# A change to a kernel

A Trainium2 kernel in raw Bass. Each change is traced through the code before it is run; then its result is given, and at the end why.

## The inputs

From the reference program:

~~~python
kernel_name = 'mk_decoder_postln_d2_seqx_r2_49fa31'
~~~

The reference program's inputs, by name, type and shape:

~~~text
x: float32 [2, 2048, 512]
ctx_1024: float32 [2, 77, 512]
L0_attn_A: float32 [512, 16, 16]
L0_attn_Bp: float32 [512, 16]
L0_attn_Cp: float32 [512, 16]
L0_attn_Dp: float32 [512]
L0_attn_Wg: float32 [512, 512]
L0_attn_bg: float32 [512]
L0_attn_gamma: float32 [512]
L0_attn_beta: float32 [512]
L0_xattn_Wk: float32 [512, 512]
L0_xattn_Wv: float32 [512, 512]
L0_xattn_bv: float32 [512]
L0_xattn_Wq: float32 [512, 512]
L0_xattn_bq: float32 [512]
L0_xattn_Wo: float32 [512, 512]
L0_xattn_bo: float32 [512]
L0_ffn_w_gate: float32 [1536, 512]
L0_ffn_w_up: float32 [1536, 512]
L0_ffn_w_down: float32 [512, 1536]
L1_attn_in_proj_w: float32 [2048, 512]
L1_attn_conv_w: float32 [1024, 1, 4]
L1_attn_conv_b: float32 [1024]
L1_attn_x_proj_w: float32 [33, 1024]
L1_attn_dt_proj_w: float32 [1024, 1]
L1_attn_dt_proj_b: float32 [1024]
L1_attn_A_log: float32 [16]
L1_attn_D: float32 [1024]
L1_attn_out_proj_w: float32 [512, 1024]
L1_attn_ln_g: float32 [1024]
L1_attn_ln_b: float32 [1024]
L1_xattn_Wq: float32 [512, 512]
L1_xattn_bq: float32 [512]
L1_xattn_Wk: float32 [512, 512]
L1_xattn_bk: float32 [512]
L1_xattn_Wv: float32 [512, 512]
L1_xattn_bv: float32 [512]
L1_xattn_Wo: float32 [512, 512]
L1_xattn_bo: float32 [512]
L1_ffn_rhs: float32 [512, 512]
~~~

## The kernel

This version passes the check below. Parts that the changes do not touch are left out, as marked.

~~~python
from contextlib import ExitStack
import numpy as np
import concourse.bass as bass
from concourse import mybir
ALU = mybir.AluOpType
ACT = mybir.ActivationFunctionType
AX = mybir.AxisListType
F32 = mybir.dt.float32
BF16 = mybir.dt.bfloat16
B, L, D = 2, 2048, 512
T = B * L
P = 128
# ... lines 13 to 20 left out
GB = 4
# ... lines 22 to 28 left out
        for sem in self.sems:
# ... lines 30 to 35 left out
    def sb(self, name, shape, dt=F32):
        return self.ctx.enter_context(self.nc.sbuf_tensor(f"{self.stage}_{name}", shape, dt))
    def ps(self, name, shape, dt=F32):
        return self.ctx.enter_context(self.nc.psum_tensor(f"{self.stage}_{name}", shape, dt))
    def sem(self, name, free=0):
        self.sems.append(self.nc.alloc_semaphore(name=f"{self.stage}_{name}"))
        if free:
            self.free[self.sems[-1].name] = free
        return self.sems[-1]
def gate_stage(nc, x_t, wg_t, bg, xgp):
    NT = 512
    with ExitStack() as ctx:
        s = Scope(nc, ctx, "gate")
        w = s.sb("w", [P, KD, D])
        bias = s.sb("bias", [P, KD])
# ... lines 51 to 60 left out
        def _(sp):
            sp.dma_start(w[:], wg_t.rearrange("(k p) e -> p k e", p=P)).then_inc(w_in, 16)
            sp.dma_start(bias[:], bg).then_inc(w_in, 16)
# ... lines 64 to 84 left out
        def _(act):
            act.wait_ge(w_in, 33)
            with act.Fori(0, T // NT // 2) as i:
                for u in range(2):
                    act.wait_ge(prod, 1 + i * (2 * KD))
                    for e in range(KD):
                        act.wait_ge(mm, 1 + i * (2 * KD) + (u * KD + e + 1))
                        nc.scalar.activation(g[:, u, e], ps[:, u, e], ACT.Sigmoid,
                                             bias=bias[:, e:e + 1]).then_inc(gated, 1)
# ... lines 94 to 109 left out
def powers_stage(nc, a_pk, b_pk, c_pk, dp_pk, e0, mask, ident, keep, hp_d):
    HB = G // GB
    NS = 4
    with ExitStack() as ctx:
# ... lines 114 to 218 left out
        def _(dve):
            dve.wait_ge(cst, 1 + 16 * 7)
            with dve.Fori(0, HB // NS) as i:
# ... lines 222 to 237 left out
                for u in range(NS):
                    dve.wait_ge(h_mm[u], 1 + i + 1)
                    hb = bass.ds((i * NS + u) * GB, GB)
                    nc.vector.scalar_tensor_tensor(out=h[:, hb], in0=ps1[:, u, :, 64], scalar=e0s[:, 0:1], in1=dp[:, hb],
                                                   op0=ALU.add, op1=ALU.add).then_inc(h_ok[u], 1)
def ssm_stage(nc, xgp, keep, hp_d, mask, ident, ygp):
    HB = G // GB
    with ExitStack() as ctx:
# ... lines 246 to 249 left out
        bd = s.sb("bd", [P, 2, 2, GB, P])
# ... lines 251 to 298 left out
        def _(pool):
            pool.wait_ge(cst, 33)
            with pool.Fori(0, HB // 2) as i:
                for u in range(2):
                    pool.wait_ge(kmm[u], 1 + i * LV)
                    expand(nc.gpsimd, bd[:, u, 1], keep["bk"][:, bass.ds((i * 2 + u) * GB, GB)], msk[:]).then_inc(bdr[u], 1)
                    expand(nc.gpsimd, bd[:, u, 0], keep["pw"][:, 0, bass.ds((i * 2 + u) * GB, GB)], msk[:]).then_inc(bdr[u], 1)
                for l in range(1, LV):
                    for u in range(2):
# ... lines 308 to 311 left out
                        expand(nc.gpsimd, bd[:, u, l % 2], keep["pw"][:, l, bass.ds((i * 2 + u) * GB, GB)], msk[:]).then_inc(bdr[u], 1)
        @block.vector
        def _(dve):
            dve.wait_ge(cst, 33)
            dve.wait_ge(toep, 1 + 16 * TAU)
            with dve.Fori(0, HB // 2) as i:
# ... lines 318 to 321 left out
                for l in range(LV):
                    for u in range(2):
# ... lines 324 to 331 left out
                        nc.vector.tensor_tensor(sv, sv, kv, ALU.add).then_inc(kad[u], 1)
        @block.tensor
        def _(pe):
            pe.wait_ge(cst, 33)
            with pe.Fori(0, HB // 2) as i:
                for u in range(2):
                    pe.wait_ge(bdr[u], 1 + i * (LV + 1) + 1)
                    pe.wait_ge(yev[u], 1 + i)
                    for g in range(GB):
                        last = nc.tensor.transpose(psa[:, u, g, 0:P], bd[:, u, 1, g], idn[:])
# ... lines 342 to 348 left out
                for l in range(LV):
                    for u in range(2):
# ... lines 351 to 355 left out
                        for g in range(GB):
                            sv = S[:, u, g].rearrange("p (b j) -> p b j", b=B)
                            kv = psb[:, u, g].rearrange("p (b j) -> p b j", b=B)
                            last = nc.tensor.matmul(kv[:, :, sh:], bd[:, u, l % 2, g], sv[:, :, 0:NJ - sh], start=True, stop=True)
# ... lines 360 to 369 left out
def context_stage(nc, ctx_t, w, rows, keep, ident):
    with ExitStack() as ctx:
# ... lines 372 to 425 left out
        def _(act):
# ... lines 427 to 429 left out
            for e in range(KD):
                last = nc.scalar.activation(vp[:, e], ps[:, 4 + e, 0:NC], ACT.Identity, bias=bv0[:, e:e + 1])
            last.then_inc(ev, 1)
            act.wait_ge(mm, 4)
            for e in range(KD):
                last = nc.scalar.activation(keep["k1"][:, e], ps[:, e, 0:NC], ACT.Identity, bias=bk1[:, e:e + 1])
# ... lines 436 to 445 left out
class Norms:
# ... lines 447 to 462 left out
    def take_root(self, nc, act, i, eps):
        act.wait_ge(self.aggr, 1 + i * NU + NU)
        nc.scalar.activation(self.sd[:], self.mv[:, :, 1], ACT.Sqrt, bias=eps).then_inc(self.root, 1)
    def apply(self, nc, out, src, u):
        return nc.vector.tensor_scalar(out, src, self.mv[:, u, 0:1], self.rs[:, u:u + 1], ALU.subtract, ALU.mult)
def attn0_stage(nc, ygp, x_d, gamma, beta, bo, ident, keep, x2_d, amax_d):
    SC = float(D) ** -0.5
    with ExitStack() as ctx:
# ... lines 471 to 490 left out
        names = ["cst", "set", "yin0", "yin1", "xin0", "xin1", "ytr", "aok", "agm", "abt", "sum", "x1ok", "xtr", "xte", "sc", "mxo", "nmo",
                 "ex", "rpo", "prn", "ptr", "pte", "vo", "res", "x2ok", "amo", "st", "out", "seen"]
# ... lines 493 to 498 left out
        NB = T // P // NU
# ... lines 500 to 510 left out
        def blocks(eng, front, pair, back):
# ... lines 512 to 516 left out
            back(NB - 1, 1)
# ... lines 518 to 550 left out
        def _(pool):
# ... lines 552 to 555 left out
            with pool.Fori(0, NB) as i:
                for u in range(NU):
# ... lines 558 to 560 left out
                    nc.gpsimd.tensor_tensor(a[:, u], a[:, u], bt[:], ALU.add).then_inc(q["abt"], 1)
        @block.tensor
        def _(pe):
# ... lines 564 to 581 left out
            def scores(m):
                pe.wait_ge(q["ex"], 1 + m * NU)
# ... lines 584 to 608 left out
            def back(m, v):
# ... lines 610 to 612 left out
            blocks(pe, front, pair, back)
        @block.scalar
        def _(act):
# ... lines 616 to 620 left out
            def exps(m):
                act.wait_ge(q["nmo"], 1 + m + 1)
                for u in range(NU):
                    nc.scalar.activation(pr[:, u], sps[:, u * LC:(u + 1) * LC], ACT.Exp, bias=nm[:, u:u + 1], scale=SC, accum_out=sm[:, u:u + 1]).then_inc(q["ex"], 1)
# ... lines 625 to 632 left out
            def pair(n, m, v, more):
                na.take_root(nc, act, n, eps[:])
                copy_x1(m)
                exps(m)
# ... lines 637 to 639 left out
            def back(m, v):
                copy_x1(m)
                exps(m)
                copy_probs(m)
                nd.take_root(nc, act, m, eps[:])
            blocks(act, front, pair, back)
        @block.vector
        def _(dve):
# ... lines 648 to 656 left out
            def add_x(n, v):
                for u in range(NU):
                    dve.wait_ge(q["abt"], 1 + n * NU + u + 1)
                    dve.wait_ge(q[f"xin{v}"], 1 + (n - v) * (NU * 8) + NU * 16)
                    nc.vector.tensor_tensor(a[:, u], a[:, u], x[:, v, u], ALU.add).then_inc(q["sum"], 1)
# ... lines 662 to 673 left out
            def normalise(m):
                dve.wait_ge(q["ex"], 1 + m * NU + NU)
# ... lines 676 to 679 left out
            def add_attention(m, v):
                for u in range(NU):
                    dve.wait_ge(q["vo"], 1 + m * NU + u + 1)
                    nc.vector.tensor_tensor(r2[:, u], big[:, u % 2], x1[:, v, u], ALU.add).then_inc(q["res"], 1)
# ... lines 684 to 707 left out
            def back(m, v):
# ... lines 709 to 712 left out
            blocks(dve, front, pair, back)
# ... lines 714 to 717 left out
TB = 512
def weights_stage(nc, w_up, w_gate, w_down, ident, upT, gateT, downT):
    with ExitStack() as ctx:
        s = Scope(nc, ctx, "wq")
        idn = s.sb("idn", [P, P])
        NB = 2
# ... lines 724 to 742 left out
        def _(dve):
            for n in range(len(tiles)):
# ... lines 745 to 755 left out
                nc.vector.tensor_scalar(w[:, b], w[:, b], MAGIC, MAGIC, ALU.add, ALU.subtract).then_inc(t2, 1)
# ... lines 757 to 770 left out
        def _(act):
            for n, (_, dst, j) in enumerate(tiles):
                for q in range(3):
# ... lines 774 to 776 left out
                    if n < 8:
                        o = dst[:, :, (3 * j + q) * P:(3 * j + q + 1) * P]
                    else:
                        o = dst[:, 4 * q:4 * q + 4, j * P:(j + 1) * P]
# ... lines 781 to 806 left out
def up_gate_stage(nc, scx, x2_d, amx_d, ident, upT, gateT, up_d, gate_d, amu_d, amg_d):
    with ExitStack() as ctx:
# ... lines 809 to 822 left out
        NB = T // TB
# ... lines 824 to 826 left out
        def _(sp):
            xs.load(sp, amx_d)
            sp.dma_start(idn[:], ident).then_inc(cst, 16)
            with sp.Fori(0, NB // 2) as i:
# ... lines 831 to 833 left out
                for v in range(2):
                    for m in range(M):
                        n = v * M + m
                        dst = (up_d, gate_d)[m % 2].rearrange("(h p) t -> h p t", p=P)[m // 2]
                        sp.wait_ge(ev, 1 + i * (2 * M) + n + 1)
                        sp.wait_ge(mxd, 1 + i * (2 * M) + n + 1)
                        sp.dma_start(dst[:, bass.ds((i * 2 + v) * TB, TB)], o[:, n % NO]).then_inc(st[n % NO], 16)
# ... lines 841 to 849 left out
        def _(dve):
            xs.dve_part(nc, dve)
            dve.wait_ge(xs.ok, 2)
            with dve.Fori(0, NB // 2) as i:
                dve.wait_ge(xin, 1 + i * 32 + 32)
                for v in range(2):
                    nc.vector.tensor_scalar(x[:, v], x[:, v], xs.mul, MAGIC, ALU.mult, ALU.add).then_inc(qa, 1)
                    dve.wait_ge(qa, 1 + i * 2 + v + 1)
                    nc.vector.tensor_scalar(x[:, v], x[:, v], MAGIC, None, ALU.subtract).then_inc(qb, 1)
# ... lines 859 to 890 left out
        def _(act):
            act.wait_ge(xs.ok, 2)
            with act.Fori(0, NB // 2) as i:
# ... lines 894 to 898 left out
                for v in range(2):
                    for m in range(M):
# ... lines 901 to 903 left out
                        nc.scalar.activation(o[:, n % NO], ps[:, n % 6], ACT.Copy, scale=xs.s).then_inc(ev, 1)
CW_ = 2048
NT_ = HB_ * T // CW_
def gate_chain_stage(nc, scx, gate_d, amg_d, g2_d, am2_d):
    NB = 4
    with ExitStack() as ctx:
# ... lines 910 to 937 left out
        def _(pool):
            nc.gpsimd.memset(magic[:], -MAGIC).then_inc(mset, 1)
            gs.pool_part(nc, pool)
            with pool.Fori(0, NI) as i:
                for u in range(NB):
                    pool.wait_ge(sg, 1 + i * NB + u + 1)
                    pool.sem_inc(seen)
                    nc.gpsimd.tensor_scalar(z[:, u], z[:, u], 65536.0, MAGIC, ALU.mult, ALU.add).then_inc(b1, 1)
        @block.scalar
        def _(act):
            act.wait_ge(mset, 2)
            with act.Fori(0, NI) as i:
                for u in range(NB):
                    act.wait_ge(a1, 1 + i * NB + u + 1)
                    nc.scalar.activation(g[:, u], g[:, u], ACT.Identity, bias=magic[:]).then_inc(a2, 1)
                    act.wait_ge(a2, 1 + i * NB + u + 1)
                    act.wait_ge(st[u], 1 + i * 16)
                    nc.scalar.activation(z[:, u], g[:, u], ACT.Sigmoid, scale=gs.s).then_inc(sg, 1)
# ... lines 956 to 961 left out
        def _(dve):
            gs.dve_part(nc, dve)
            dve.wait_ge(gs.ok, 2)
            def round_gate(i, u):
                dve.wait_ge(gin[u], 1 + i * 16 + 16)
                nc.vector.tensor_scalar(g[:, u], g[:, u], gs.mul, MAGIC, ALU.mult, ALU.add).then_inc(a1, 1)
            def multiply(i, u):
                dve.wait_ge(b1, 1 + i * NB + u + 1)
                nc.vector.tensor_scalar(z[:, u], z[:, u], MAGIC, 65535.0, ALU.subtract, ALU.min).then_inc(b2, 1)
# ... lines 971 to 981 left out
def product_stage(nc, scx, g2_d, up_d, am2_d, amu_d, o_d, amo_d):
    NB = 4
    with ExitStack() as ctx:
# ... lines 985 to 1016 left out
        def _(pool):
# ... lines 1018 to 1021 left out
            with pool.Fori(0, NI) as i:
                for u in range(NB):
                    pool.wait_ge(zin[u], 1 + i * 16 + 16)
                    pool.sem_inc(seen)
                    nc.gpsimd.tensor_scalar(z[:, u], z[:, u], us.mul, MAGIC, ALU.mult, ALU.add).then_inc(b1, 1)
        @block.scalar
        def _(act):
            act.wait_ge(mset, 2)
            def unmagic(i, u):
                act.wait_ge(a1, 1 + i * NB + u + 1)
                nc.scalar.activation(g[:, u], g[:, u], ACT.Identity, bias=magic[:]).then_inc(a2, 1)
# ... lines 1033 to 1045 left out
        def _(dve):
# ... lines 1047 to 1051 left out
            def round_gate(i, u):
                dve.wait_ge(gin[u], 1 + i * 16 + 16)
                nc.vector.tensor_scalar(g[:, u], g[:, u], s2.mul, MAGIC, ALU.mult, ALU.add).then_inc(a1, 1)
            def multiply(i, u):
                dve.wait_ge(a2, 1 + i * NB + u + 1)
                dve.wait_ge(b1, 1 + i * NB + u + 1)
                nc.vector.scalar_tensor_tensor(out=z[:, u], in0=z[:, u], scalar=MAGIC, in1=g[:, u], op0=ALU.subtract, op1=ALU.mult).then_inc(pr, 1)
# ... lines 1059 to 1067 left out
def down_stage(nc, scx, o_d, amo_d, downT, x2_d, x3_d):
    with ExitStack() as ctx:
# ... lines 1070 to 1103 left out
        def _(dve):
# ... lines 1105 to 1108 left out
            def round_o(n, v):
                dve.wait_ge(oin, 1 + n * 16 + 16)
                nc.vector.tensor_scalar(o[:, v], o[:, v], os_.mul, MAGIC, ALU.mult, ALU.add).then_inc(a1, 1)
                dve.wait_ge(a1, 1 + n + 1)
                nc.vector.tensor_scalar(o[:, v], o[:, v], MAGIC, None, ALU.subtract).then_inc(a2, 1)
            def finish(n, v):
                dve.wait_ge(xin, 1 + n * 16 + 16)
                for u in range(NU):
                    dve.wait_ge(mm, 1 + 2 * NU + n * NU + u + 1)
                    nc.vector.scalar_tensor_tensor(out=x[:, u], in0=ps[:, v, u], scalar=os_.s, in1=x[:, u], op0=ALU.mult, op1=ALU.add).then_inc(res, 1)
# ... lines 1119 to 1144 left out
        @block.scalar
        def _(act):
            act.wait_ge(st0, 2)
            with act.Fori(0, NI) as i:
                nn.take_root(nc, act, i, eps[:])
                act.wait_ge(yok, 1 + i * NU + NU)
                act.dma_start(yr[bass.ds(i, 1)].rearrange("n p a d -> (n p) a d"), y[:]).then_inc(st, 16)
            act.wait_ge(st, 1 + NI * 16)
def dram(nc, name, shape, dt=F32):
    return nc.dram_tensor(name, shape, dt, kind="Internal").ap()
def ffn_layer(nc, w_up, w_gate, w_down, ident, x2_d, amx_d, x3_d):
    with ExitStack() as ctx:
        s = Scope(nc, ctx, "ffn")
        scx = s.sb("scx", [P, 10])
        upT, gateT, downT = s.sb("upT", [P, KD, HID]), s.sb("gateT", [P, KD, HID]), s.sb("downT", [P, HB_, D])
        up_d, gate_d, g2_d, o_d = [dram(nc, f"ffn_{n}", [HID, T]) for n in ("up_d", "gate_d", "g2_d", "o_d")]
        amu, amg = [dram(nc, f"ffn_{n}", [P, T // TB, HB_]) for n in ("amu", "amg")]
        am2, amo = [dram(nc, f"ffn_{n}", [P, NT_]) for n in ("am2", "amo")]
        weights_stage(nc, w_up, w_gate, w_down, ident, upT, gateT, downT)
        up_gate_stage(nc, scx, x2_d, amx_d, ident, upT, gateT, up_d, gate_d, amu, amg)
        amu, amg = [a.rearrange("p n h -> p (n h)") for a in (amu, amg)]
        gate_chain_stage(nc, scx, gate_d, amg, g2_d, am2)
        product_stage(nc, scx, g2_d, up_d, am2, amu, o_d, amo)
        down_stage(nc, scx, o_d, amo, downT, x2_d, x3_d)
DI = 1024
CB = DI // P
NS = 16
NX = 2 * NS + 1
def inner_stage(nc, x3_d, ident, win_t, conv_w, conv_b, xp_t, dtw, dtb, a_log, sel_b, keepA, viol, u_d, dt_d, w_d, xd_d, xt_d):
    NB = T // TB
    with ExitStack() as ctx:
        s = Scope(nc, ctx, "in")
        idn = s.sb("idn", [P, P])
        win = s.sb("win", [P, KD, DI])
        cw, cb = s.sb("cw", [P, CB, 4]), s.sb("cb", [P, CB])
        xp = s.sb("xp", [P, CB, NX])
        wd, bd = s.sb("wd", [P, CB]), s.sb("bd", [P, CB])
        isb = s.sb("isb", [NX, P])
        one = s.sb("one", [1, P])
        al = s.sb("al", [P, NS])
        x = s.sb("x", [P, 4, D])
        xt = s.sb("xt", [P, KD, TB])
# ... lines 1187 to 1193 stand in the diff
        q3, r3 = s.sb("q3", [P, 3]), s.sb("r3", [P, 3])
        um, vb, eb, hb_ = s.sb("um", [P, CB]), s.sb("vb", [P, 2, CB]), s.sb("eb", [P, CB]), s.sb("hb", [P, 2, CB])
        slow, fast = s.sb("slow", [P, 1]), s.sb("fast", [P, 1])
        ps = s.ps("ps", [P, 2, TB])
        ac = s.ps("ac", [P, 2, TB])
# ... lines 1199 to 1209 stand in the diff
        xt_v = xt_d.rearrange("(k p) t -> p k t", p=P)
        u_v = u_d.rearrange("(c p) t -> p c t", p=P)
        RG = KD + CB
        LB = 3
        @block.sync
        def _(sp):
            sp.dma_start(idn[:], ident).then_inc(idl, 16)
            sp.dma_start(x[:], xr[0]).then_inc(xin, 16)
# ... lines 1218 to 1252 stand in the diff
            pe.wait_ge(ones, 2)
            def transposes(n):
                pe.wait_ge(xin, 1 + n * 16 + 16)
                for k in range(KD):
                    r = n * RG + k
                    pe.wait_ge(rev, 1 + max(r - 1, 0))
                    for a in range(4):
                        last = nc.tensor.transpose(ps[:, r % 2, a * P:(a + 1) * P], x[:, a, k * P:(k + 1) * P], idn[:])
                    last.then_inc(rmm, 1)
                pe.wait_ge(rev, 1 + n * RG + KD)
            def project(n, c):
                r = n * RG + KD + c
                pe.wait_ge(rev, 1 + r - 1)
                for k in range(KD):
                    last = nc.tensor.matmul(ps[:, r % 2], win[:, k, c * P:(c + 1) * P], xt[:, k], start=(k == 0), stop=(k == KD - 1))
                last.then_inc(rmm, 1)
            def x_proj(m):
                pe.wait_ge(uok, 1 + m * CB + CB)
                pe.wait_ge(rl, 1 + m * CB)
                pe.wait_ge(ab, 1 + m * CB)
                for c in range(CB):
                    last = nc.tensor.matmul(px[0:NX], xp[:, c], u[:, m % 2, c], start=(c == 0), stop=(c == CB - 1))
                last.then_inc(xdm, 1)
            def spread_dt(m):
                pe.wait_ge(xde, 1 + m + 1)
                nc.tensor.matmul(px[:], one[:], xd[0:1], start=True, stop=True).then_inc(pdm, 1)
            for n in range(NB + 1):
                m = n - 1
                if n < NB:
                    transposes(n)
                    if n == 0:
                        pe.wait_ge(cst, 1 + 8 * 16)
                    project(n, 0)
                if m >= 0:
                    x_proj(m)
                if n < NB:
                    project(n, 1)
                if m >= 0:
                    spread_dt(m)
                if n < NB:
                    for c in range(2, CB):
                        project(n, c)
        @block.scalar
        def _(act):
            def copy_xt(n):
                act.wait_ge(xts, 1 + n * 16)
                for k in range(KD):
                    r = n * RG + k
                    act.wait_ge(rmm, 1 + r + 1)
                    nc.scalar.copy(xt[:, k], ps[:, r % 2]).then_inc(rev, 1)
            def copy_xi(n, c):
                r = n * RG + KD + c
                act.wait_ge(rmm, 1 + r + 1)
                act.wait_ge(cv, 1 + max(n - 1, 0) * CB + (c + 1 if n else 0))
                if n + 1 < NB and n + 1 != NB // B:
                    nc.scalar.copy(xi[:, (n + 1) % 2, c, 0:3], ps[:, r % 2, TB - 3:TB]).then_inc(halo, 1)
                elif n + 1 < NB:
                    act.sem_inc(halo)
                nc.scalar.copy(xi[:, n % 2, c, 3:], ps[:, r % 2]).then_inc(rev, 1)
            def copy_xd(m):
                act.wait_ge(xdm, 1 + m + 1)
                act.wait_ge(xst, 1 + m * 16)
                act.wait_ge(xr_, 1 + 2 * m)
                act.wait_ge(pdm, 1 + m)
                nc.scalar.copy(xd[:], px[0:NX]).then_inc(xde, 1)
            def exps(m, cs):
                act.wait_ge(pdm, 1 + m + 1)
                for c in cs:
# ... lines 1321 to 1328 stand in the diff
            def logs(m, cs):
                for c in cs:
# ... lines 1331 to 1337 stand in the diff
                    if c == 0 and n > 1:
                        act.wait_ge(ust[n % 2], 1 + n // 2 * 16)
                        act.wait_ge(xdm, 1 + n - 1)
# ... lines 1341 to 1366 stand in the diff
                    act.wait_ge(bl, 2)
                    nc.scalar.activation(vb[:, 1], eb[:], ACT.Ln, bias=1.0).then_inc(bl, 1)
        @block.gpsimd
        def _(pool):
            nc.gpsimd.memset(one[:], 1.0).then_inc(ones, 1)
# ... lines 1372 to 1405 stand in the diff
            nc.vector.tensor_scalar(al[:], al[:], 5.0, None, ALU.min).then_inc(nok, 1)
            nc.vector.memset(xi[:, 0, :, 0:3], 0.0).then_inc(halo, CB)
            dve.wait_ge(ak, 2)
            nc.vector.tensor_scalar(keepA[:], al[:], -1.0, None, ALU.mult).then_inc(nok, 1)
            dve.wait_ge(nok, 3)
            nc.vector.tensor_reduce(slow[:], keepA[:], AX.X, ALU.max).then_inc(nok, 1)
            nc.vector.tensor_reduce(fast[:], keepA[:], AX.X, ALU.min).then_inc(nok, 1)
            def conv(n, c):
                i = n * CB + c
                dve.wait_ge(rev, 1 + n * RG + KD + c + 1)
                dve.wait_ge(cv, 1 + max(i - 1, 0))
                dve.wait_ge(halo, 1 + n * CB + c + 1)
                a = ac[:, c % 2]
                nc.vector.tensor_scalar(a, xi[:, n % 2, c, 3:], cw[:, c, 3:4], cb[:, c:c + 1], ALU.mult, ALU.add).then_inc(cvc, 1)
                for k in range(3):
                    dve.wait_ge(cvc, 1 + 3 * i + k + 1)
                    if k == 2:
                        dve.wait_ge(uok, 1 + (i - CB + 1 if n else 0))
                    o = nc.vector.scalar_tensor_tensor(out=a if k < 2 else acc[:, c], in0=xi[:, n % 2, c, k:k + TB], scalar=cw[:, c, k:k + 1], in1=a,
                                                       op0=ALU.mult, op1=ALU.add)
                    o.then_inc(cvc if k < 2 else cv, 1)
            def extremes(m):
                dve.wait_ge(xde, 1 + m + 1)
                nc.vector.tensor_reduce(xmx[:, m:m + 1], xd[:], AX.X, ALU.max).then_inc(xr_, 1)
                nc.vector.tensor_reduce(xmn[:, m:m + 1], xd[:], AX.X, ALU.min).then_inc(xr_, 1)
            def largest_u(m, h):
                cs = slice(h * (CB // 2), (h + 1) * (CB // 2))
                dve.wait_ge(uok, 1 + m * CB + CB)
                nc.vector.tensor_reduce(mxu[:, m, cs], u[:, m % 2, cs], AX.X, ALU.max, apply_absolute_value=True).then_inc(umd, 1)
            def dts(m, cs):
                for c in cs:
# ... lines 1437 to 1447 stand in the diff
                dve.wait_ge(bq, 2)
                nc.vector.tensor_reduce(q3[0:1, 0:1], xmx[0:1], AX.X, ALU.max).then_inc(bq, 1)
                nc.vector.tensor_scalar(xmn[:], xmn[:], -1.0, None, ALU.mult).then_inc(bv, 1)
                dve.wait_ge(bv, 2)
                nc.vector.tensor_reduce(q3[0:1, 1:2], xmn[0:1], AX.X, ALU.max).then_inc(bq, 1)
                nc.vector.tensor_tensor(xmx[:], xmx[:], xmn[:], ALU.max).then_inc(bv, 1)
                nc.vector.tensor_reduce(um[:], mxu[:].rearrange("p n c -> p c n"), AX.X, ALU.max).then_inc(bv, 1)
                dve.wait_ge(bv, 4)
                nc.vector.tensor_scalar(xmx[:], xmx[:], isb[:, 0:1], None, ALU.mult).then_inc(ak, 1)
                dve.wait_ge(ak, 3)
                nc.vector.tensor_reduce(q3[0:NX, 2:3], xmx[:], AX.X, ALU.max).then_inc(bq, 1)
            def bounds():
                dve.wait_ge(br, 4)
                nc.vector.tensor_scalar(vb[:, 0], wd[:], r3[:, 0:1], None, ALU.mult).then_inc(ak, 1)
                nc.vector.tensor_scalar(vb[:, 1], wd[:], r3[:, 1:2], -1.0, ALU.mult, ALU.mult).then_inc(ak, 1)
                dve.wait_ge(ak, 5)
                nc.vector.tensor_tensor(vb[:, 0], vb[:, 0], vb[:, 1], ALU.max).then_inc(ak, 1)
                dve.wait_ge(ak, 6)
                nc.vector.tensor_tensor(vb[:, 0], vb[:, 0], bd[:], ALU.add).then_inc(bv, 1)
                nc.vector.tensor_scalar(slow[:], slow[:], -1.0, 1e-30, ALU.mult, ALU.max).then_inc(nok, 1)
                dve.wait_ge(nok, 6)
                nc.vector.reciprocal(slow[:], slow[:]).then_inc(nok, 1)
                dve.wait_ge(nok, 7)
                dve.wait_ge(bl, 3)
                nc.vector.tensor_scalar(eb[:], vb[:, 1], 1.00001, 1e-4, ALU.mult, ALU.max).then_inc(ak, 1)
                dve.wait_ge(ak, 7)
                nc.vector.tensor_scalar(eb[:], eb[:], 10.0, None, ALU.min).then_inc(ak, 1)
                dve.wait_ge(ak, 8)
                nc.vector.scalar_tensor_tensor(out=hb_[:, 0], in0=eb[:], scalar=slow[:, 0:1], in1=um[:], op0=ALU.add, op1=ALU.mult).then_inc(ak, 1)
                nc.vector.tensor_tensor(hb_[:, 1], eb[:], um[:], ALU.mult).then_inc(ak, 1)
                dve.wait_ge(ak, 10)
                nc.vector.tensor_reduce(viol[:, 0:2], hb_[:], AX.X, ALU.max).then_inc(ak, 1)
                dve.wait_ge(ak, 11)
                nc.vector.tensor_scalar(viol[:, 0:1], viol[:, 0:1], r3[:, 2:3], 99.9, ALU.mult, ALU.is_gt).then_inc(ak, 1)
                nc.vector.tensor_scalar(viol[:, 1:2], viol[:, 1:2], r3[:, 2:3], 9.99, ALU.mult, ALU.is_gt).then_inc(ak, 1)
# ... lines 1483 to 1513 stand in the diff
            bounds()
I32 = mybir.dt.int32
EXP_LOW = 2.0611536224385579e-09
TC = 1024
def scan_stage(nc, keepA, viol, ident, win_t, dt_d, w_d, xd_d, xt_d, y_d, z_d):
    NCH = T // TC
    CPB = NCH // B
    NU_ = NCH * CB * NS
    CU = CB * NS
    RX, RZ = 4, 4
    with ExitStack() as ctx:
        s = Scope(nc, ctx, "sc")
        idn = s.sb("idn", [P, P])
        Bm, Cm = s.sb("Bm", [P, NS, TC]), s.sb("Cm", [P, NS, TC])
        dt, w = s.sb("dt", [P, 2, TC]), s.sb("w", [P, 2, TC])
        X = s.sb("X", [P, RX, TC])
        Z = s.sb("Z", [P, RZ, TC])
        H = s.sb("H", [P, TC])
        xz, wz, zo = s.sb("xz", [P, KD, TB]), s.sb("wz", [P, KD, P]), s.sb("zo", [P, TB])
        yo = s.sb("yo", [P, TC])
        hc = s.sb("hc", [P, CU])
        tmp = s.sb("tmp", [P, 1])
        fl, fa, fi = s.sb("fl", [P, 1]), s.sb("fa", [P, 1]), s.sb("fi", [P, 1], I32)
        A = s.ps("A", [P, 2, TC])
        yp = s.ps("yp", [P, TC])
        zp = s.ps("zp", [P, 2, TB])
        cst, f1, f2, f3, ex, db, sn, cd, yev, yst, zm, zev, zst, seen = [
            s.sem(n) for n in ("cst", "f1", "f2", "f3", "ex", "db", "sn", "cd", "yev", "yst", "zm", "zev", "zst", "seen")]
        cp, mm, hcs = s.sem("cp", free=2), s.sem("mm", free=RZ), s.sem("hcs", free=8)
        bc = [s.sem(f"bc{n}") for n in range(NS)]
        din = [s.sem(f"din{n}") for n in range(2)]
        xin, wzi = [[s.sem(f"{n}{q}") for q in range(KD)] for n in ("xin", "wzi")]
        s.start()
        block = ctx.enter_context(nc.Block())
        def place(k):
            i, c, n = k // CU, k // NS % CB, k % NS
            return i, c, n
        def on_pool(n):
            return n % 4 == 3
        def pooled(k):
            return k // 4
# ... lines 1555 to 1560 left out
        def _(sp):
            sp.dma_start(idn[:], ident).then_inc(cst, 16)
            def load_dt_w(j):
                i, c = divmod(j, CB)
                cols = slice(i * TC, (i + 1) * TC)
                sp.dma_start(dt[:, j % 2], dt_d[c * P:(c + 1) * P, cols]).then_inc(din[j % 2], 16)
                sp.dma_start(w[:, j % 2], w_d[c * P:(c + 1) * P, cols]).then_inc(din[j % 2], 16)
            def load_b_c(i, n):
                cols = slice(i * TC, (i + 1) * TC)
                sp.dma_start(Bm[:, n], xd_d[1 + n:2 + n, cols].partition_broadcast(P)).then_inc(bc[n], 16)
                sp.dma_start(Cm[:, n], xd_d[1 + NS + n:2 + NS + n, cols].partition_broadcast(P)).then_inc(bc[n], 16)
# ... lines 1572 to 1583 left out
            for k in range(NU_):
                i, c, n = place(k)
                j, t, q = k // NS, k // UZ, k // 2 % KD
                if n == 0 and j and j + 1 < NCH * CB:
                    sp.wait_ge(ex, 1 + j * NS)
# ... lines 1589 to 1630 left out
        def _(act):
            def decay(k):
# ... lines 1633 to 1637 left out
                nc.scalar.activation(A[:, k % 2], dt[:, j % 2], ACT.Exp, scale=keepA[:, n:n + 1]).then_inc(ex, 1)
# ... lines 1639 to 1695 left out
        def _(dve):
# ... lines 1697 to 1702 left out
            with dve.If(flag == 0):
                for k in range(NU_):
# ... lines 1705 to 1707 left out
                    dve.wait_ge(ex, 1 + k + 1)
# ... lines 1709 to 1714 left out
                    nc.vector.tensor_tensor_scan(h if on_pool(n) else a, a, X[:, k % RX], 0.0 if first else hc[:, k % CU:k % CU + 1], ALU.mult, ALU.add).then_inc(sn, 1)
# ... lines 1716 to 1720 left out
            with dve.If(flag == 1):
                with dve.Fori(0, B) as b:
                    for r in range(CPB):
                        with dve.Fori(0, CB) as c:
                            for n in range(NS):
# ... lines 1726 to 1729 left out
                                dve.wait_ge(ex, 1 + k + 1)
# ... lines 1731 to 1743 left out
                                else:
                                    nc.vector.scalar_tensor_tensor(out=tmp[:], in0=a[:, 0:1], scalar=hc[:, bass.ds(c * NS + n, 1)], in1=x[:, 0:1], op0=ALU.mult, op1=ALU.add)
                                    dve.drain()
                                    nc.vector.tensor_scalar(h[:, 0:1], tmp[:], 100.0, -100.0, ALU.min, ALU.max)
                                with dve.Fori(1, TC) as t:
                                    dve.drain()
                                    nc.vector.scalar_tensor_tensor(out=tmp[:], in0=a[:, bass.ds(t, 1)], scalar=h[:, bass.ds(t - 1, 1)], in1=x[:, bass.ds(t, 1)], op0=ALU.mult, op1=ALU.add)
# ... lines 1751 to 1759 left out
def outer_stage(nc, ln_g, ln_b, skip, wout_t, y_d, u_d, z_d, x3_d, x4_d):
    with ExitStack() as ctx:
# ... lines 1762 to 1778 left out
        NB = T // TB
# ... lines 1780 to 1782 left out
        def blocks(eng, front, pair, back):
# ... lines 1784 to 1788 left out
            back(NB - 1, 1)
        @block.sync
        def _(sp):
# ... lines 1792 to 1827 left out
            def back(m, v):
                load_x(m)
                store(m)
            blocks(sp, front, pair, back)
# ... lines 1832 to 1876 left out
        def _(act):
            act.wait_ge(q["cst"], 1 + 16 * 6)
            def front(n, v):
# ... lines 1880 to 1886 left out
                nc.scalar.activation(rt[:, 0], pm[:, 1], ACT.Sqrt, bias=eps[:]).then_inc(q["sd"], 1)
                for c in range(CB):
                    act.wait_ge(q["nr"], 1 + n * CB + c + 1)
                    nc.scalar.activation(y[:, v, c], y[:, v, c], ACT.Identity, bias=bc[:, c:c + 1], scale=gc[:, c:c + 1]).then_inc(q["gb"], 1)
# ... lines 1891 to 1895 left out
        def _(dve):
            def centre(n, v):
                dve.wait_ge(q["mm"], 1 + n + 1)
                nc.vector.tensor_tensor(y[:, v], y[:, v], pm[:, 0].unsqueeze(1).broadcast_to([P, CB, TB]), ALU.subtract).then_inc(q["ctr"], 1)
            def scale_skip(n, v):
# ... lines 1901 to 1907 left out
                for c in range(CB):
                    dve.wait_ge(q["gb"], 1 + n * CB + c + 1)
                    nc.vector.scalar_tensor_tensor(out=y[:, v, c], in0=u[:, c], scalar=dc[:, c:c + 1], in1=y[:, v, c], op0=ALU.mult, op1=ALU.add).then_inc(q["du"], 1)
            def residual(m, tiles):
                dve.wait_ge(q["xin"], 1 + m * 16 + 16)
                for a in tiles:
                    dve.wait_ge(q["om"], 1 + m * NU + a + 1)
                    nc.vector.tensor_tensor(x[:, a], po[:, a], x[:, a], ALU.add).then_inc(q["res"], 1)
# ... lines 1916 to 1932 left out
            def back(m, v):
                residual(m, range(NU))
                norm(m)
            blocks(dve, front, pair, back)
NH, HD = 16, 32
HB4 = P // HD
def final_stage(nc, x4_d, ident, wq, bq, wo_, bo, rhs_t, keep, out_d):
    SC = 1.0 / float(np.sqrt(np.float32(HD)))
    HK = HB4 * LC
    with ExitStack() as ctx:
# ... lines 1943 to 1965 left out
        names = ("cst", "set", "zero", "keys", "w1", "w2", "w4", "w5", "wt", "wte", "xin", "xtr", "xte", "qm", "qe", "sc", "mxo", "sub", "ex", "smo",
                 "rpo", "prn", "ptr", "pte", "vals", "pv", "ate", "om", "res", "x5ok", "la", "lb", "lc", "qa", "qk", "qtr", "qte",
# ... lines 1968 to 1971 left out
        NB = T // TB
# ... lines 1973 to 1979 left out
        def blocks(front, pair, back, eng):
# ... lines 1981 to 1985 left out
            back(NB - 1, 1)
# ... lines 1987 to 2023 left out
        def _(pe):
# ... lines 2025 to 2115 left out
            def back(m, v):
# ... lines 2117 to 2119 left out
            blocks(front, pair, back, pe)
        @block.scalar
        def _(act):
# ... lines 2123 to 2127 left out
            def queries(n):
# ... lines 2129 to 2131 left out
                for e in range(KD):
                    act.wait_ge(q["qm"], 1 + n * KD + e + 1)
                    nc.scalar.activation(qt[:, e], big[:, e], ACT.Identity, bias=bqs[:, e:e + 1]).then_inc(q["qe"], 1)
            def exps(n, a):
                act.wait_ge(q["sub"], 1 + n * (NU * KD) + a * KD + KD)
                nc.scalar.activation(pr[:, a % 2], pr[:, a % 2], ACT.Exp, scale=SC).then_inc(q["ex"], 1)
# ... lines 2138 to 2153 left out
            def pair(n, m, v, more):
                exps(n, 0)
                exps(n, 1)
                turned(n, 0)
                turned(n, 1)
                exps(n, 2)
                exps(n, 3)
# ... lines 2161 to 2173 left out
            def back(m, v):
# ... lines 2175 to 2177 left out
            blocks(front, pair, back, act)
        @block.vector
        def _(dve):
            dve.wait_ge(q["cst"], 1 + 16 * 6)
            nc.vector.tensor_reduce(rs_[:], q5[:], AX.X, ALU.max, apply_absolute_value=True).then_inc(q["w1"], 1)
            dve.wait_ge(q["w1"], 2)
            nc.vector.tensor_scalar(rs_[:], rs_[:], 1e-12, 1.0 / 127.0, ALU.max, ALU.mult).then_inc(q["w1"], 1)
            dve.wait_ge(q["w1"], 3)
            nc.vector.reciprocal(ri[:], rs_[:]).then_inc(q["w1"], 1)
            dve.wait_ge(q["w1"], 4)
            for e in range(KD):
                nc.vector.tensor_scalar(q5[:, e], q5[:, e], ri[:, e:e + 1], MAGIC, ALU.mult, ALU.add).then_inc(q["w2"], 1)
            dve.wait_ge(q["w2"], 1 + KD)
            nc.vector.tensor_scalar(q5[:], q5[:], MAGIC, None, ALU.subtract).then_inc(q["w5"], 1)
# ... lines 2192 to 2195 left out
            for g in range(HB4):
                rows = slice(g * HD, (g + 1) * HD)
# ... lines 2198 to 2200 left out
            def less_max(n, a):
# ... lines 2202 to 2208 left out
                for j in range(KD):
                    nc.vector.tensor_tensor(pv[:, j], sv[:, j], m4[:, j].unsqueeze(2).broadcast_to([P, HB4, LC]), ALU.subtract).then_inc(q["sub"], 1)
            def sums(n, a):
                dve.wait_ge(q["ex"], 1 + n * NU + a + 1)
                nc.vector.tensor_reduce(sm[:, a % 2], pr[:, a % 2], AX.X, ALU.add).then_inc(q["smo"], 1)
                dve.wait_ge(q["smo"], 1 + n * NU + a + 1)
                nc.vector.reciprocal(rp[:, a % 2], sm[:, a % 2]).then_inc(q["rpo"], 1)
            def residual(m, v):
                for a in range(NU):
                    dve.wait_ge(q["om"], 1 + m * NU + a + 1)
                    nc.vector.tensor_tensor(r5[:, a], big[:, a], x[:, v, a], ALU.add).then_inc(q["res"], 1)
            def norm_round(m):
# ... lines 2221 to 2231 left out
                nc.vector.tensor_scalar(ls[:], lm[:], 1e-12, 1.0 / 127.0, ALU.max, ALU.mult).then_inc(q["lb"], 1)
                dve.wait_ge(q["lb"], 1 + m + 1)
                nc.vector.reciprocal(li[:], ls[:]).then_inc(q["lc"], 1)
                dve.wait_ge(q["lc"], 1 + m + 1)
                for a in range(NU):
                    nc.vector.tensor_scalar(q5[:, a], x5[:, a], li[:, a:a + 1], MAGIC, ALU.mult, ALU.add).then_inc(q["qa"], 1)
                for a in range(NU):
                    dve.wait_ge(q["qa"], 1 + m * NU + a + 1)
                    nc.vector.tensor_scalar(q5[:, a], q5[:, a], MAGIC, None, ALU.subtract).then_inc(q["qk"], 1)
            def finish(m):
# ... lines 2242 to 2244 left out
                for a in range(NU):
                    dve.wait_ge(q["ia"], 1 + m * NU + a + 1)
                    nc.vector.tensor_tensor(q5[:, a], q5[:, a], x5[:, a], ALU.add).then_inc(q["ib"], 1)
# ... lines 2248 to 2267 left out
            def back(m, v):
# ... lines 2269 to 2271 left out
            blocks(lambda n, v: pair(n, None, v, True), pair, back, dve)
def build(nc, x_d, x_t, ctx_t, w, ident, mask, e0, sel, out_d):
    with ExitStack() as ctx:
        sb = lambda n, sh: ctx.enter_context(nc.sbuf_tensor("keep_" + n, sh, F32))
# ... lines 2276 to 2341 left out
~~~

## The check

Each version is built for the chip and then run in the instruction-level simulator with its race detector on. The run must end, and the outputs must be finite and agree with the reference within bounds. A version can fail by a data race, a semaphore race, a deadlock, NaN or inf, wrong values, a read of memory that it has not written, or a refusal by the build. The simulator fills memory that was never written with NaN and refuses most reads of bytes that still belong to an earlier tile. The race detector takes semaphore waits and drains, with what follows from them, as order. Queue order serves between TensorE's matmuls and transposes, except in the row-tile case below; on another engine it does not order a compute instruction's write after an earlier compute instruction's read, whatever the distance. It also counts as data races, when nothing orders them, two engines on one PSUM bank and 32-partition quadrant, reads included; two matmuls from different row tiles of one tiling mode into one bank and quadrant; and two Pool instructions in which different Q7 cores both read or both write the same 16 partitions, the cores being counted from each operand's start partition. A wait on an engine's compute instruction covers its earlier compute instructions. Most reads of SBUF or PSUM bytes last written under another tensor's name are refused, padding included.

## Change 1, to the kernel above

~~~diff
--- before.py
+++ after.py
@@ -1187,7 +1187,8 @@
         xi = s.sb("xi", [P, 2, CB, TB + 3])
         acc = s.sb("acc", [P, CB, TB])
         u = s.sb("u", [P, 2, CB, TB])
-        E, Wm, V, Wp = [s.sb(n, [P, CB, TB]) for n in ("E", "Wm", "V", "Wp")]
+        E = s.sb("E", [P, CB, TB])
+        Wm, V = s.sb("Wm", [P, 2, CB, TB]), s.sb("V", [P, 2, CB, TB])
         xd = s.sb("xd", [NX, TB])
         mxu = s.sb("mxu", [P, NB, CB])
         xmx, xmn = s.sb("xmx", [NX, NB]), s.sb("xmn", [NX, NB])
@@ -1199,11 +1200,11 @@
         px = s.ps("px", [P, TB])
         lb = s.ps("lb", [P, 3, TB])
         cst, idl, ones, xin, rmm, rev, xic, cvc, cv, halo = [s.sem(n) for n in ("cst", "idl", "ones", "xin", "rmm", "rev", "xic", "cvc", "cv", "halo")]
-        uok, xdm, xde, pdm, ab, rl, ex, w1, r0, pt1 = [s.sem(n) for n in ("uok", "xdm", "xde", "pdm", "ab", "rl", "ex", "w1", "r0", "pt1")]
+        uok, xdm, xde, pdm, ab, rl, ex, p1, w1, r0, pt1 = [s.sem(n) for n in ("uok", "xdm", "xde", "pdm", "ab", "rl", "ex", "p1", "w1", "r0", "pt1")]
         ln, ds, dtk, wk, xr_, umd, xst, xts = [s.sem(n) for n in ("ln", "ds", "dtk", "wk", "xr", "umd", "xst", "xts")]
         ust = [s.sem("ust0"), s.sem("ust1")]
         nok, ak, bq, br, bv, bl, hz = [s.sem(n) for n in ("nok", "ak", "bq", "br", "bv", "bl", "hz")]
-        dst, wst = [[s.sem(f"{n}{c}") for c in range(CB)] for n in ("dst", "wst")]
+        dst, wst = [[[s.sem(f"{n}{v}{c}") for c in range(CB)] for v in range(2)] for n in ("dst", "wst")]
         s.start()
         block = ctx.enter_context(nc.Block())
         xr = x3_d.rearrange("(n a p) d -> n p a d", a=4, p=P)
@@ -1218,35 +1219,35 @@
             for t, v in ((win, win_t.rearrange("(k p) e -> p k e", p=P)[:, :, 0:DI]), (cw, conv_w), (cb, conv_b), (xp, xp_t), (wd, dtw),
                          (bd, dtb), (al, a_log), (isb, sel_b)):
                 sp.dma_start(t[:], v).then_inc(cst, 16)
-            for n in range(NB + 1):
-                m = n - 1
-                cols, back = slice(n * TB, (n + 1) * TB), slice(m * TB, (m + 1) * TB)
+            for n in range(NB + 2):
+                m, l = n - 1, n - 2
+                cols, back, last = [slice(i * TB, (i + 1) * TB) for i in (n, m, l)]
                 if n < NB:
                     sp.wait_ge(rev, 1 + n * RG + KD)
                     sp.dma_start(xt_v[:, :, cols], xt[:]).then_inc(xts, 16)
                     if n + 1 < NB:
                         sp.wait_ge(rmm, 1 + n * RG + KD)
                         sp.dma_start(x[:], xr[n + 1]).then_inc(xin, 16)
-                if m >= 0:
+                if 0 <= m < NB:
+                    sp.wait_ge(uok, 1 + m * CB + CB)
+                    sp.dma_start(u_v[:, :, back], u[:, m % 2]).then_inc(ust[m % 2], 16)
                     sp.wait_ge(xde, 1 + m + 1)
                     sp.dma_start(xd_d[:, back], xd[:]).then_inc(xst, 16)
+                if l >= 0:
                     for c in range(CB):
-                        sp.wait_ge(dtk, 1 + m * CB + c + 1)
-                        sp.dma_start(dt_d[c * P:(c + 1) * P, back], Wm[:, c]).then_inc(dst[c], 16)
-                if n < NB:
-                    sp.wait_ge(uok, 1 + n * CB + CB)
-                    sp.dma_start(u_v[:, :, cols], u[:, n % 2]).then_inc(ust[n % 2], 16)
-                if m >= 0:
+                        sp.wait_ge(dtk, 1 + l * CB + c + 1)
+                        sp.dma_start(dt_d[c * P:(c + 1) * P, last], Wm[:, l % 2, c]).then_inc(dst[l % 2][c], 16)
                     for c in range(CB):
-                        sp.wait_ge(wk, 1 + m * CB + c + 1)
-                        sp.dma_start(w_d[c * P:(c + 1) * P, back], Wp[:, c]).then_inc(wst[c], 16)
+                        sp.wait_ge(wk, 1 + l * CB + c + 1)
+                        sp.dma_start(w_d[c * P:(c + 1) * P, last], V[:, l % 2, c]).then_inc(wst[l % 2][c], 16)
             for t in (xst, xts):
                 sp.wait_ge(t, 1 + NB * 16)
             for t in ust:
                 sp.wait_ge(t, 1 + NB // 2 * 16)
             for c in range(CB):
-                sp.wait_ge(dst[c], 1 + NB * 16)
-                sp.wait_ge(wst[c], 1 + NB * 16)
+                for v in range(2):
+                    sp.wait_ge(dst[v][c], 1 + NB // 2 * 16)
+                    sp.wait_ge(wst[v][c], 1 + NB // 2 * 16)
         @block.tensor
         def _(pe):
             pe.wait_ge(idl, 17)
@@ -1321,8 +1322,8 @@
                     act.wait_ge(pt1, 1 + max(m - 1, 0) * CB + (c + 1 if m else 0))
                     nc.scalar.activation(E[:, c], px[:], ACT.Abs, scale=wd[:, c:c + 1], bias=bd[:, c:c + 1]).then_inc(ab, 1)
                 for c in cs:
-                    act.wait_ge(ds, 1 + max(m - 1, 0) * CB + (c + 1 if m else 0))
-                    nc.scalar.activation(V[:, c], px[:], ACT.Relu, scale=wd[:, c:c + 1], bias=bd[:, c:c + 1]).then_inc(rl, 1)
+                    act.wait_ge(wst[m % 2][c], 1 + m // 2 * 16)
+                    nc.scalar.activation(V[:, m % 2, c], px[:], ACT.Relu, scale=wd[:, c:c + 1], bias=bd[:, c:c + 1]).then_inc(rl, 1)
                 for c in cs:
                     act.wait_ge(ab, 1 + m * CB + c + 1)
                     nc.scalar.activation(E[:, c], E[:, c], ACT.Exp, scale=-1.0).then_inc(ex, 1)
@@ -1331,7 +1332,7 @@
                     i = m * CB + c
                     act.wait_ge(w1, 1 + i + 1)
                     act.wait_ge(dtk, 1 + max(i - LB + 1, 0))
-                    nc.scalar.activation(lb[:, i % LB], Wm[:, c], ACT.Ln, bias=1.0).then_inc(ln, 1)
+                    nc.scalar.activation(lb[:, i % LB], Wm[:, m % 2, c], ACT.Ln, bias=1.0).then_inc(ln, 1)
             def silus(n):
                 for c in range(CB):
                     act.wait_ge(cv, 1 + n * CB + c + 1)
@@ -1341,26 +1342,28 @@
                         act.wait_ge(wk, 1 + (n - 1) * CB)
                         act.wait_ge(umd, 1 + (n - 1) * 2)
                     nc.scalar.activation(u[:, n % 2, c], acc[:, c], ACT.Silu).then_inc(uok, 1)
-            for n in range(NB + 1):
-                m = n - 1
+            for n in range(NB + 2):
+                m, l = n - 1, n - 2
                 if n < NB:
                     copy_xt(n)
                 if n == 0:
                     act.wait_ge(nok, 2)
                     nc.scalar.activation(al[:], al[:], ACT.Exp).then_inc(ak, 1)
-                if m >= 0:
+                if 0 <= m < NB:
                     silus(m)
                 if n < NB:
                     copy_xi(n, 0)
-                if m >= 0:
+                if l >= 0:
+                    logs(l, (0, 1, 2, 3))
+                if 0 <= m < NB:
                     copy_xd(m)
                 for c in range(1, CB):
                     if n < NB:
                         copy_xi(n, c)
-                    if m >= 0 and c <= 4:
-                        exps(m, (2 * c - 2, 2 * c - 1))
-                    if m >= 0 and c >= 5:
-                        logs(m, ((0, 1, 2), (3, 4, 5), (6, 7))[c - 5])
+                    if l >= 0 and c in (1, 2):
+                        logs(l, (2 * c + 2, 2 * c + 3))
+                    if 0 <= m < NB and c in (3, 4, 5, 6):
+                        exps(m, (2 * c - 6, 2 * c - 5))
                 if n == NB:
                     act.wait_ge(bv, 5)
                     nc.scalar.activation(eb[:], vb[:, 0], ACT.Exp).then_inc(bl, 1)
@@ -1372,34 +1375,42 @@
             nc.gpsimd.memset(q3[:], -3.0e38).then_inc(bq, 1)
             def one_plus(m, c):
                 pool.wait_ge(ex, 1 + m * CB + c + 1)
-                pool.wait_ge(dst[c], 1 + m * 16)
-                pool.wait_ge(wk, 1 + max(m - 1, 0) * CB + (c + 1 if m else 0))
-                nc.gpsimd.tensor_scalar(Wm[:, c], E[:, c], 1.0, -1.0, ALU.add, ALU.add).then_inc(w1, 1)
+                pool.wait_ge(dst[m % 2][c], 1 + m // 2 * 16)
+                pool.wait_ge(wk, 1 + max(m - 2, 0) * CB + (c + 1 if m > 1 else 0))
+                nc.gpsimd.tensor_scalar(Wm[:, m % 2, c], E[:, c], 1.0, 1.0, ALU.mult, ALU.add).then_inc(p1, 1)
+            def less_one(m, c):
+                pool.wait_ge(p1, 1 + m * CB + c + 1)
+                nc.gpsimd.tensor_scalar(Wm[:, m % 2, c], Wm[:, m % 2, c], 1.0, -1.0, ALU.mult, ALU.add).then_inc(w1, 1)
             def lost(m, c):
                 pool.wait_ge(w1, 1 + m * CB + c + 1)
-                nc.gpsimd.tensor_tensor(E[:, c], E[:, c], Wm[:, c], ALU.subtract).then_inc(r0, 1)
+                nc.gpsimd.tensor_tensor(E[:, c], E[:, c], Wm[:, m % 2, c], ALU.subtract).then_inc(r0, 1)
             def relu_plus(m, c):
                 pool.wait_ge(r0, 1 + m * CB + c + 1)
                 pool.wait_ge(rl, 1 + m * CB + c + 1)
-                nc.gpsimd.tensor_tensor(V[:, c], V[:, c], E[:, c], ALU.add).then_inc(pt1, 1)
-            for n in range(1, NB + 1):
-                m = n - 1
-                for c in range(3):
-                    one_plus(m, c)
-                for c in range(CB):
-                    if c + 3 < CB:
-                        one_plus(m, c + 3)
-                    lost(m, c)
-                    relu_plus(m, c)
-                if n == NB:
+                nc.gpsimd.tensor_tensor(V[:, m % 2, c], V[:, m % 2, c], E[:, c], ALU.add).then_inc(pt1, 1)
+            def times_u(l, c):
+                pool.wait_ge(dtk, 1 + l * CB + c + 1)
+                pool.wait_ge(uok, 1 + l * CB + c + 1)
+                nc.gpsimd.tensor_tensor(V[:, l % 2, c], Wm[:, l % 2, c], u[:, l % 2, c], ALU.mult).then_inc(wk, 1)
+            for n in range(1, NB + 2):
+                m, l = n - 1, n - 2
+                if l >= 0:
+                    for c in range(CB):
+                        times_u(l, c)
+                if m < NB:
+                    for c in range(CB):
+                        one_plus(m, c)
+                        if c:
+                            lost(m, c - 1)
+                        less_one(m, c)
+                        if c:
+                            relu_plus(m, c - 1)
+                    lost(m, CB - 1)
+                    relu_plus(m, CB - 1)
+                if m == NB - 1:
                     pool.wait_ge(bq, 5)
                     for j in range(3):
                         nc.gpsimd.partition_all_reduce(r3[:, j:j + 1], q3[:, j:j + 1], P, bass.bass_isa.ReduceOp.max).then_inc(br, 1)
-                for c in range(CB):
-                    pool.wait_ge(dtk, 1 + m * CB + c + 1)
-                    pool.wait_ge(uok, 1 + m * CB + c + 1)
-                    pool.wait_ge(wst[c], 1 + m * 16)
-                    nc.gpsimd.tensor_tensor(Wp[:, c], Wm[:, c], u[:, m % 2, c], ALU.mult).then_inc(wk, 1)
         @block.vector
         def _(dve):
             dve.wait_ge(cst, 1 + 8 * 16)
@@ -1437,11 +1448,11 @@
                     i = m * CB + c
                     dve.wait_ge(ln, 1 + i + 1)
                     dve.wait_ge(pt1, 1 + i + 1)
-                    nc.vector.tensor_tensor(lb[:, i % LB], lb[:, i % LB], V[:, c], ALU.add).then_inc(ds, 1)
+                    nc.vector.tensor_tensor(lb[:, i % LB], lb[:, i % LB], V[:, m % 2, c], ALU.add).then_inc(ds, 1)
                 for c in cs:
                     i = m * CB + c
                     dve.wait_ge(ds, 1 + i + 1)
-                    nc.vector.tensor_scalar(Wm[:, c], lb[:, i % LB], 1e-4, 10.0, ALU.max, ALU.min).then_inc(dtk, 1)
+                    nc.vector.tensor_scalar(Wm[:, m % 2, c], lb[:, i % LB], 1e-4, 10.0, ALU.max, ALU.min).then_inc(dtk, 1)
             def gather_bounds():
                 dve.wait_ge(xr_, 1 + 2 * NB)
                 dve.wait_ge(umd, 1 + 2 * NB)
@@ -1483,31 +1494,26 @@
                 nc.vector.tensor_scalar(viol[:, 2:3], fast[:], -1.999, None, ALU.is_lt).then_inc(ak, 1)
                 dve.wait_ge(ak, 14)
             for n in range(NB):
-                m = n - 1
-                if n > 1:
-                    dts(n - 2, (5, 6, 7))
+                m, l = n - 1, n - 2
                 if n == NB // B:
                     dve.wait_ge(cv, 1 + n * CB)
                     nc.vector.memset(xi[:, n % 2, :, 0:3], 0.0).then_inc(hz, 1)
                     dve.wait_ge(hz, 2)
                 for c in range(CB):
                     conv(n, c)
-                    if m >= 0:
+                    if l >= 0 and c in (0, 1, 2):
+                        dts(l, ((0, 1), (4, 5), (6, 7))[c])
                         if c == 0:
-                            largest_u(m, 0)
-                            largest_u(m, 1)
-                        if c == 1:
-                            extremes(m)
-                        if c == 5:
-                            dts(m, (0, 1))
-                        if c == 6:
-                            dts(m, (2, 3))
-                        if c == 7:
-                            dts(m, (4,))
-            dts(NB - 2, (5, 6, 7))
-            extremes(NB - 1)
+                            dts(l, (2, 3))
+                    if m >= 0 and c in (3, 4):
+                        largest_u(m, c - 3)
+                    if m >= 0 and c == 5:
+                        extremes(m)
+            for c in range(0, CB, 2):
+                dts(NB - 2, (c, c + 1))
             largest_u(NB - 1, 0)
             largest_u(NB - 1, 1)
+            extremes(NB - 1)
             gather_bounds()
             for c in range(CB):
                 dts(NB - 1, (c,))
~~~

### Trace

1. The diff, in order.
   - Buffers: `Wp` goes; `Wm` and `V` become `[P, 2, CB, TB]`; `E` is unchanged.
   - Semaphores: `p1` is new; `dst` and `wst` go from 8 to 16 each, indexed [block parity][c].
   - SP: the loop runs `NB + 2` trips with `l = n - 2`; the u store moves to block m, the dt and w stores to block l, and w is stored from `V`.
   - ACT `exps` and `logs` take parity slots. The relu now waits on `wst` in place of `ds`.
   - ACT main loop: `NB + 2` trips, `logs` on block l, `exps` and `silus` on block m.
   - Pool: `one_plus` is split into two instructions, `times_u` writes `V`, and the loop is reordered.
   - DVE: `dts` takes block l inside the loop; the tail becomes dts(6), `largest_u`, `extremes`, `gather_bounds`, dts(7).

2. Does the space hold? The printed tensors of `inner_stage` sum as follows. idn 512, win 16384, cw/cb 160, xp 1056, wd/bd 64, isb and one 1024, al 64, x and xt 16384, xi 32960, acc 16384, u 32768, E 16384, Wm and V 65536, xd 2048, small ones 544. The total is 202272 bytes. The passing `scan_stage` sums to about 201744 bytes beside the same kept tensors, 528 bytes less. About 208 KiB is usable, which is 212992 bytes. The kept tensors are left out, so the exact total cannot be formed; the near-equal scan stage gives no sign of a refusal. PSUM stays at 2 + 2 + 1 + 3 = 8 banks.

3. Can Pool overwrite `Wm` too early? For m = 2, c = 0, `one_plus` waits `dst[0][0]` at 17, which is the store of block 0. It also waits `wk` at 1 + 0 + 1 = 2, which is `times_u(0, 0)`, the last reader on Pool. The Ln read precedes `ds`, then `dtk`, then that `wk`. Both kinds of reader are ordered.

4. Can the relu overwrite `V` too early? For m = 2 it waits `wst[0][c]` at 17. That store waited on `wk` of block 0, which follows `dtk`, which follows the DVE add that read `V`. For m = 0 and m = 1 the value required is 1, and the slot is fresh. `E` is still guarded by `pt1` of block m - 1. This closes by the chain.

5. Is the new Pool split ordered? `less_one` waits `p1`, `lost` waits `w1`, and `relu_plus` waits `r0` and `rl`. Each semaphore counts m * CB + c + 1 in issue order: c rises by one per trip, with `lost(c-1)` issued after `one_plus(c)` but before `less_one(c)`. Every read after write on Pool has its wait. The operands are SBUF only, which is legal, as the Trainium skill says that GpSimd cannot touch PSUM.

6. Is `u` still safe, with `times_u` now one trip later? `silus(n)` at c == 0 waits `wk` at 1 + (n - 1) * 8, which covers blocks 0 to n - 2, and slot n % 2 was last used by block n - 2. `ust` at 1 + n // 2 * 16 covers the store. For n = 2: `wk` >= 9 and `ust[0]` >= 17. That holds.

7. Do the middle trips advance? Take n = 4, m = 3, l = 2.
   - ACT runs `copy_xt(4)`, `silus(3)`, `copy_xi(4, 0)`, then logs(2, 0..3). The log of c = 3 is i = 19 and waits `dtk` at 1 + 17 = 18, which is block 2, c = 0.
   - DVE reaches dts(2, (0, 1)) right after conv(4, 0), which needs only `copy_xi(4, 0)`.
   - logs(2, (4, 5)) follows `copy_xi(4, 1)`, and DVE asks for it after conv(4, 1).
   - `times_u(2)` on Pool asks only for `dtk` and `uok` of block 2, so it does not hold up this trip.
   The steady state has no cycle.

8. The last trips on ACT. At n = 8, m = 7 and l = 6. It issues silus(7), logs(6, 0..3), copy_xd(7), logs(6, (4..7)) and exps(7, all). Then the unchanged lines run: `if n == NB:` and `act.wait_ge(bv, 5)`. Only at n = 9, with l = 7, does ACT issue logs(7, ...). So `ln` has had 7 * 8 = 56 increments when ACT reaches the `bv` wait, and stands at 57.

9. Who raises `bv` to 5? It starts at 1. `gather_bounds` adds one for the `xmn` scale, one for the `xmx` maximum and one for the `um` reduce, giving 4. The fourth increment is in `bounds()`: `nc.vector.tensor_tensor(vb[:, 0], vb[:, 0], bd[:], ALU.add).then_inc(bv, 1)`. No other printed line of the stage increments `bv`.

10. When does DVE call `bounds()`? Its tail is dts(6), `largest_u(7)`, `extremes(7)`, `gather_bounds()`, then `for c in range(CB):` with `dts(NB - 1, (c,))`, and `bounds()` last. dts(7, (0,)) has i = 56 and waits `ln` at 1 + 56 + 1 = 58. DVE waits in program order, so `bounds()` cannot be reached before `ln` is 58.

11. Could anything break the circle? `ln` is incremented only in `logs` on ACT, and ACT stands at `bv` >= 5 with `bv` at 4. DVE stands at `ln` >= 58 with `ln` at 57. Pool finishes the all-reduces, since `bq` reaches 5 in `gather_bounds`, and then stands in `times_u(7, 0)` at `dtk` >= 58. SP waits on the same `dtk` in its last trip. Before the change the loop ended at n == NB, and logs(7) was issued earlier in that same trip, ahead of the `bv` wait. The extra trip has put the producer behind the wait, so the circle is closed.

12. Weighing. Steps 3 to 6 show ordered accesses with no race, and step 2 gives no ground for a refusal. The circle of steps 8 to 11 rests on printed lines and fixed counts, and is met on every schedule once the pipeline reaches n == NB. The forecast is a hang, with ACT waiting on `bv` and DVE on `ln`.

Verdict before the run: it deadlocks (chance of passing: 2 in 100).

### Result

The version deadlocked.

~~~text
DeadlockException: Deadlock detected!
simulate(): machine quiescent with 8 timeline(s) still parked — deadlock:
  Core 0: DVE waits for ACT, ACT waits for DVE.
  The program has branches, so an instruction said to be still to come may never run.
  Core 0: DVE is stuck at I-11812 (EventSemaphore, just before kernel.py:1451): in_ln (Sem121) is 57 and must be >= 58. ACT I-9819 (Activation, kernel.py:1335) would add 1, but comes 4 instructions after I-9814, where ACT is stuck; 7 more instructions would add to it.
  Core 0: ACT is stuck at I-9814 (Activation, kernel.py:1369): in_bv (Sem135) is 4 and must be >= 5. DVE I-11857 (TensorTensor, kernel.py:1477) would add 1, but comes 27 instructions after I-11812, where DVE is stuck.
  Core 0: PL is stuck at I-10722 (EventSemaphore, just before kernel.py:1394): in_dtk (Sem123) is 57 and must be >= 58. DVE I-11815 (TensorScalarPtr, kernel.py:1455) would add 1, but comes 2 instructions after I-11812, where DVE is stuck; 7 more instructions would add to it.
  Core 0: SP is stuck at I-8041 (DMACopy, kernel.py:1239): in_dtk (Sem123) is 57 and must be >= 58. DVE I-11815 (TensorScalarPtr, kernel.py:1455) would add 1, but comes 2 instructions after I-11812, where DVE is stuck; 7 more instructions would add to it.
  Core 0: PE is stuck at I-11884 (EventSemaphore, just after kernel.py:1279): barrier_Pool_Activation_PE_DVE_SP_release (Sem97) is 0 and must be >= 1. PL I-11891 (EventSemaphore, just before kernel.py:34) would a
~~~

## Trying a fix

Step 11 found it. The message has ACT at kernel.py:1369 with `in_bv` 4 of 5, and DVE at 1451 with `in_ln` 57 of 58. The `bounds()` activations must follow logs(7), so their condition has to name the added trip, n == NB + 1.

~~~diff
--- before.py
+++ after.py
@@ -1365,5 +1365,5 @@
                     if 0 <= m < NB and c in (3, 4, 5, 6):
                         exps(m, (2 * c - 6, 2 * c - 5))
-                if n == NB:
+                if n == NB + 1:
                     act.wait_ge(bv, 5)
                     nc.scalar.activation(eb[:], vb[:, 0], ACT.Exp).then_inc(bl, 1)
~~~

ACT now issues all of logs(7) before the `bv` wait. Each needs `w1`, already given by Pool, and `dtk` two blocks of `lb` back, which DVE supplies in dts(6) and while it runs dts(7). DVE then reaches `bounds()` and raises `bv` to 5, and ACT raises `bl` to 3. Counts and space do not change. The remaining risk is a race or a wrong value in the last trip, which the hang hid; the slot waits of steps 3 to 6 speak against it. Chance of passing: 93 in 100.

The patched version passed the check.

The run confirms the cure; the patched version was not run on a chip. It adds no wait and keeps every part of the change: only the two `bounds()` activations move to the tenth trip, where DVE could not have asked for them sooner. The forecast's "two blocks of `lb` back" is wrong: `act.wait_ge(dtk, 1 + max(i - LB + 1, 0))` with `LB = 3` asks for the clamp three channel tiles back. No other printed line needs mending.

## Why change 1 failed

The rule that decides the case is that a wait blocks every later instruction of its own engine, so a producer must not stand behind a wait that depends on it through another engine. It comes from the code and the message. Before the change, the place of `logs` inside the trip n == NB protected the `bv` wait. A chip would hang too, since the semaphore counts can never be met (not run).

The trace in hindsight. Steps 8 to 11 decided it, and they hold. Step 2 rested partly on kept tensors that are left out; the build accepted the version, so the space doubt is settled. The patched version carries the same buffers and waits as steps 3 to 6, so in the simulator those doubts close as well. Step 7's middle trips are borne out, since the failing run reached block 7. Its remark that conv(4, 0) needs only `copy_xi(4, 0)` is too short: its last tap also waits `uok` at 1 + 25 = 26. The first SiLU of silus(3) gives that count, and ACT issues it before `copy_xi(4, 0)`, so the conclusion stands.

To carry over. When a software pipeline gains a trip and a producer moves into it, check every block left under the old last-trip test: a wait there may now stand ahead of the producer that it depends on through another engine.
